# A change to a kernel

A Trainium2 kernel in raw Bass. Each change is traced through the code before it is run; then its result is given, and at the end why.

## The inputs

From the reference program:

~~~python
kernel_name = 'mk_conv_preact_d2_conv_nchw128_a2fc7b'
~~~

The reference program's inputs, by name, type and shape:

~~~text
x: float32 [16, 128, 64, 64]
L0_conv_w_conv: float32 [128, 128, 3, 3]
L0_conv_w_off: float32 [18, 128, 3, 3]
L0_conv_b_off: float32 [18]
L0_conv_w_mask: float32 [9, 128, 3, 3]
L0_conv_b_mask: float32 [9]
L1_conv_ln1_g: float32 [128]
L1_conv_ln1_b: float32 [128]
L1_conv_skip_scale: float32 [128]
L1_conv_skip_scale2: float32 [128]
L1_conv_ln2_g: float32 [128]
L1_conv_ln2_b: float32 [128]
L1_conv_in_proj_w: float32 [512, 128]
L1_conv_conv_w: float32 [256, 1, 3, 3]
L1_conv_conv_b: float32 [256]
L1_conv_x_proj_w: float32 [4, 40, 256]
L1_conv_dt_w: float32 [4, 256, 8]
L1_conv_dt_b: float32 [4, 256]
L1_conv_A_logs: float32 [1024, 16]
L1_conv_Ds: float32 [1024]
L1_conv_out_norm_g: float32 [256]
L1_conv_out_norm_b: float32 [256]
L1_conv_out_proj_w: float32 [128, 256]
L1_conv_cab_w1: float32 [42, 128, 3, 3]
L1_conv_cab_b1: float32 [42]
L1_conv_cab_w2: float32 [128, 42, 3, 3]
L1_conv_cab_b2: float32 [128]
L1_conv_ca_w1: float32 [4, 128, 1, 1]
L1_conv_ca_b1: float32 [4]
L1_conv_ca_w2: float32 [128, 4, 1, 1]
L1_conv_ca_b2: float32 [128]
~~~

## The kernel

This version passes the check below. Parts that the changes do not touch are left out, as marked.

~~~python
import numpy as np
from contextlib import ExitStack
import concourse.bass as bass
from concourse import mybir
from concourse.alu_op_type import AluOpType as ALU
F32 = mybir.dt.float32
I32 = mybir.dt.int32
ACT = mybir.ActivationFunctionType
AXIS = mybir.AxisListType
C = 128
H = W = 64
L = H * W
TAPS = 9
PH = H + 2
TY = H + 1
CELLS = TY * TY
CORNERS = 4
TILE = 128
TILES = L // TILE
GT = 3
GROUPS = TAPS // GT
NOFF = 2 * TAPS + TAPS
ROW = 512
CH = L // ROW
GROUP = 4
EPS = 1e-5
K = 4
N = 16
R = 8
DI = 2 * C
PB = K * N + K * R
PC = K * N
CM = C // 3
HALF = 64
CM2 = HALF + CM
PAIRS = 6
OB = 32
OFFS = 3 * OB
CS = C // 30
PART = 512
PARTS = L // PART
UNITS = K * PARTS
PW = PART // H
EXACT_ZERO = -104.0
LOG_MAX = 85.0
assert TILES == UNITS and PART == ROW
PACK = {}
def _pack(**widths):
    at = 0
    for name, width in widths.items():
        PACK[name] = (at, width)
        at += width
    return at
PACK_N = _pack(ident=128, group=128, woff=3 * OFFS, off_sum=NOFF, wconv=TAPS * C, in_proj=4 * C, proj_b=2 * PB, proj_c=2 * PC,
               out_proj=2 * C, ca1=CS, depthwise=TAPS, fast_rows=K, dt_b=K * 2, d_skip=K * 2,
               conv_b=2, out_g=2, out_b=2, ln1_g=1, ln1_b=1, ln2_g=1, ln2_b=1, skip=1, skip2=1, cab_b2=1, ca_b2=1)
SEED = dict(z_used=2, b_used=1, c_used=1, bc_used=1, unit_done=2, t_done=2, t_used=1, conv_done=1, image_done=1,
            oproj_done=1, tiles_done=1)
def build(nc, B, x_in, pack_in, grid_in, boff_in, convw_in, logs_in, dtw_in, cab1_in, cab2_in, ca2_in, cab1b_in, ca1b_in, out):
    ctx = ExitStack()
    with ctx:
        def sb(name, shape, dt=F32):
            return ctx.enter_context(nc.sbuf_tensor(name, shape, dt))
        table = nc.dram_tensor("cell_table", [CELLS, CORNERS * C], F32, kind="Internal").ap()
        table_v = table.rearrange("(y x) (c k) -> x y c k", y=TY, c=CORNERS)
        x1_dram = nc.dram_tensor("x1_dram", [B, C, L], F32, kind="Internal").ap()
        comb_dram = nc.dram_tensor("comb_dram", [C, TAPS * C], F32, kind="Internal").ap()
        pack = sb("pack", [128, PACK_N])
        def wt(name):
            at, width = PACK[name]
            return pack[:, at:at + width]
# ... lines 72 to 91 left out
        squeezed = sb("squeezed", [CS, 1])
        image = sb("image", [128, L])
        padded = sb("padded", [128, PH * PH])
        gathered = sb("gathered", [128, 2, GT, CORNERS * C])
        samples_t = sb("samples_t", [128, TAPS, TILE])
        weight4 = sb("weight4", [128, TILES * TAPS, CORNERS])
        index = sb("index", [128, TILES * TAPS], I32)
        index_now = sb("index_now", [128, 2, TAPS], I32)
        XS, PBC, ACC, SCR = 0, 2 * L, 4 * L, 6 * L
        arena = sb("arena", [128, SCR + (2 * 2 * 4 + 2) * PART])
        def carve(at, *shape):
            view = arena[0:shape[0], at:at + int(np.prod(shape[1:]))]
            if len(shape) == 3:
                view = view.rearrange("p (a b) -> p a b", a=shape[1])
            if len(shape) == 4:
                view = view.rearrange("p (a b c) -> p a b c", a=shape[1], b=shape[2])
            return view
        inner_x = carve(XS, 128, 2, L)
        proj_b = carve(PBC, PB, L)
        proj_c = carve(PBC + L, 128, L)
        acc = carve(ACC, 128, 2, L)
        scratch = carve(SCR, 128, 4, 4 * PART)
        step_x = carve(SCR + 16 * PART, 128, 2, PART)
        def bufs(par, j):
            s = scratch[:, 2 * par + j, :].rearrange("p (i n) -> p i n", i=4)
            return s[:, 0, :], s[:, 1, :], s[:, 2, :], s[:, 3, :], step_x[:, j, :]
        def both(par):
            s = [scratch[:, 2 * par:2 * par + 2, i * PART:(i + 1) * PART] for i in range(4)]
            return *s, step_x
        rows = carve(XS, PH, PH, C)
        offsets_t = carve(PBC + L, OFFS, L)
        x_tmp = carve(ACC, 128, L)
# ... lines 124 to 149 left out
        psum = ctx.enter_context(nc.psum_tensor("psum", [128, 8, ROW], F32))
        B_BANK, C_BANK, BC_BANK, Z_BANK, T_BANK, V_BANK = 0, 1, 2, 3, 5, 7
        names = """consts loaded logs_ready init_done comb_made stored comb_loaded waits_passed
            x_loaded x_again x1_saved x1_loaded cab_loaded
            stat_in group_mean norm_ready pad_ready trans_done rows_ready rows_zero table_ready
            offt_done offt_zero offt_ready off_ready mask_in mask_exp index_now_set pre_done
            weighted t_done t_used conv_done image_done tiles_done
            gn_in gn_mean gn_scale xg_ready mean_done centred_ready square_ready var_done scale_ready scaled_ready
            ln_ready inner_done inner_ready projected_zero proj_done proj_ready taps_done inner2_ready pb_done pb_copied pc_done pc_copied bc_made
            z_done z_used soft_ready step_ready flag_in flag_psum flag_set decay_ready decay_used
            b_done b_used c_done c_used bc_done bc_used unit_done
            omean_done ocentred osquare ovar_done oscale oscaled gate_done gate_ready gated oproj_done mixed_init
            mixed_ready hidden_zero hidden_done hidden_ready branch_done branch_ready branch_sum sq_done sq_ready
            se_done se_ready x1_added""".split()
        S = {n: ctx.enter_context(nc.semaphore(n)) for n in names}
        gather_done = [ctx.enter_context(nc.semaphore(f"gather_done_{u}")) for u in range(2)]
        early_done = [ctx.enter_context(nc.semaphore(f"early_done_{i}")) for i in range(2 * GROUPS)]
        flag_of = {"act": nc.scalar.alloc_register("fast_act"),
                   "v": nc.vector.alloc_register("fast_v"), "pe": nc.tensor.alloc_register("fast_pe")}
# ... lines 169 to 172 left out
        def wide(ap):
            return ap.rearrange("p (h w) -> p h w", w=W)
        def piece(ap, q):
            return ap[:, q * ROW:(q + 1) * ROW]
        def inner_rows(ap, q):
            return ap[:, 1 + 8 * q:9 + 8 * q, 1:1 + W]
        def tap_rows(ap, q, n):
            return ap[:, 8 * q + n // 3:8 * q + n // 3 + 8, n % 3:n % 3 + W]
        def part_of(ap, k, c):
            at = c if k < 2 else PARTS - 1 - c
            if k % 2 == 0:
                return ap[:, bass.ds(at * PART, PART)].rearrange("p (h w) -> p h w", w=W)
            return wide(ap)[:, :, bass.ds(at * PW, PW)]
        def local(ap, k):
            return ap.rearrange("p (h w) -> p h w", w=W if k % 2 == 0 else PW)
        def in_scan_order(ap, k):
            v = local(ap, k)
            return v if k % 2 == 0 else v.rearrange("p h w -> p w h")
        def linear(ap):
            return ap.rearrange("p (a b) -> p a b", b=W)
        def part2_of(ap, k, c):
            at = c if k < 2 else PARTS - 1 - c
            if k % 2 == 0:
                return ap[:, :, bass.ds(at * PART, PART)].rearrange("p j (h w) -> p j h w", w=W)
            return ap.rearrange("p j (h w) -> p j h w", w=W)[:, :, :, bass.ds(at * PW, PW)]
        def local2(ap, k):
            return ap.rearrange("p j (h w) -> p j h w", w=W if k % 2 == 0 else PW)
        def in_scan_order2(ap, k):
            v = local2(ap, k)
            return v if k % 2 == 0 else v.rearrange("p j h w -> p j w h")
        def linear2(ap):
            return ap.rearrange("p j (a b) -> p j a b", b=W)
        def spread(bank):
            return psum[:, bank:bank + 1, :].broadcast_to([128, 2, ROW])
        def own_wait(engine):
            engine.sem_inc(S["waits_passed"], 1)
        def walk(engine, unit):
            for k in range(K):
                def pair(h):
                    for par in range(2):
                        c = 2 * h + par
                        last = isinstance(c, int) and c == PARTS - 1
                        unit(k, c, par, (k, c + 1) if not last else (k + 1, 0) if k + 1 < K else None)
                if k == 0:
                    pair(0)
                with engine.Fori(1 if k == 0 else 0, PARTS // 2 - 1) as h:
                    pair(h)
                pair(PARTS // 2 - 1)
        def walk_tiles(engine, tile):
            tile(0, 0, True)
            tile(1, 1, True)
            with engine.Fori(1, TILES // 2 - 1) as h:
                for par in range(2):
                    tile(2 * h + par, par, True)
            tile(TILES - 2, 0, False)
            tile(TILES - 1, 1, False)
        def is_(t, number):
            return isinstance(t, int) and t == number
        def one_image(dram, a):
            return dram[bass.ds(a, 1), :, :].rearrange("b p l -> (b p) l")
# ... lines 233 to 242 left out
            def pre0(a):
                sp.dma_start(x_tmp, one_image(x_in, a)).then_inc(S["x_loaded"], 16)
                sp.dma_start(grid, grid_in).then_inc(S["x_loaded"], 16)
                sp.wait_ge(S["rows_ready"], (a + 1) * 16)
                own_wait(sp)
                sp.wait_ge(S["rows_zero"], a + 1)
                sp.wait_ge(S["tiles_done"], a + SEED["tiles_done"])
                own_wait(sp)
                for dy in range(2):
                    for dx in range(2):
                        sp.dma_start(table_v[:, :, 2 * dy + dx, :],
                                     rows[dx:dx + TY, dy:dy + TY, :]).then_inc(S["table_ready"], 16)
            def layer1(b, with_next):
                sp.wait_ge(S["scaled_ready"], b * 2 * CH + CH)
                own_wait(sp)
                sp.dma_start(comb.rearrange("p t d -> p (t d)"), comb_dram).then_inc(S["comb_loaded"], 16)
                sp.wait_ge(S["tiles_done"], b + 1 + SEED["tiles_done"])
                own_wait(sp)
                sp.dma_start(one_image(x1_dram, b), image[:, :]).then_inc(S["x1_saved"], 16)
                sp.wait_ge(S["x1_saved"], (b + 1) * 16)
                own_wait(sp)
                if with_next:
                    sp.wait_ge(S["xg_ready"], b + 1)
                    own_wait(sp)
                    sp.dma_start(image[:, :], one_image(x_in, b + 1)).then_inc(S["x_again"], 16)
                sp.wait_ge(S["unit_done"], (b + 1) * UNITS + SEED["unit_done"])
                own_wait(sp)
                sp.dma_start(x1, one_image(x1_dram, b)).then_inc(S["x1_loaded"], 16)
                sp.dma_start(cab1, cab1_in).then_inc(S["cab_loaded"], 16)
                sp.dma_start(cab2, cab2_in).then_inc(S["cab_loaded"], 16)
# ... lines 273 to 287 left out
        def _(act):
# ... lines 289 to 291 left out
            def exp_and_log():
                own_wait(act)
                act.preload_act_table_set("natural_log_exp_and_others")
            def inv_sqrt(dst, src, bias, scale=1.0):
                act.activation(dst, src, ACT.Ln, bias=bias, scale=scale)
                act.drain()
                return act.activation(dst, dst, ACT.Exp, scale=-0.5)
            def pixel_rows(a):
                exp_and_log()
                act.wait_ge(S["stat_in"], 2 * a + 2)
                inv_sqrt(stat[:, 3:4], stat[:, 1:2], eps[:, 0:1]).then_inc(S["norm_ready"], 1)
                for q in range(H // 4):
                    act.wait_ge(S["trans_done"], a * 16 + q + 1)
                    act.copy(rows[:, 1 + 4 * q:5 + 4 * q, :],
                             psum[0:PH, 2 + q % 2, :].rearrange("p (r k) -> p r k", r=4)).then_inc(S["rows_ready"], 1)
                act.wait_ge(S["offt_zero"], a + 1)
            def offsets(a, q):
                act.wait_ge(S["offt_done"], a * CH + q + 1)
                for i in range(3):
                    at = slice(i * OB, (i + 1) * OB)
                    to, of = (slice(1, W), slice(0, W), slice(0, W - 1))[i], (slice(0, W - 1), slice(0, W), slice(1, W))[i]
                    last = act.activation(wide(piece(offsets_t[at, :], q))[:, :, to], wide(psum[at, 4 + q % 2, :])[:, :, of],
                                          ACT.Identity, bias=boff[at, 0:1])
                last.then_inc(S["offt_ready"], 1)
            def mask_exp(a):
                act.wait_ge(S["mask_in"], a + 1)
                act.activation(mask, mask, ACT.Exp, scale=-1.0).then_inc(S["mask_exp"], 1)
            def evacuate(a, t, m):
                tile = a * TILES + t
                act.wait_ge(S["t_done"], tile * GROUPS + m + 1 + SEED["t_done"])
                if m == 0:
                    act.wait_ge(S["conv_done"], tile + SEED["conv_done"])
                act.copy(samples_t[:, m * GT:(m + 1) * GT, :],
                         psum[:, T_BANK + m % 2, 0:GT * TILE].rearrange("p (n k) -> p n k", n=GT)).then_inc(S["t_used"], 1)
            def soft(b, k, c, par, j):
                unit = (b * K + k) * PARTS + c
                e, l, sq, r, u = bufs(par, j)
                bias = wt("dt_b")[:, 2 * k + j:2 * k + j + 1]
                act.wait_ge(S["z_done"], 2 * unit + j + 1)
                act.wait_ge(S["unit_done"], unit - 1 + SEED["unit_done"])
                act.activation(e, psum[:, Z_BANK + j, :], ACT.Abs, bias=bias)
                act.activation(r, psum[:, Z_BANK + j, :], ACT.Relu, bias=bias).then_inc(S["z_used"], 1)
                act.drain()
                act.activation(e, e, ACT.Exp, scale=-1.0)
                act.drain()
                act.activation(l, e, ACT.Ln, bias=one[:, 0:1]).then_inc(S["soft_ready"], 1)
            def layer1(b, with_next):
# ... lines 339 to 346 left out
                    def into_padded(q):
                        act.wait_ge(S["scaled_ready"], base + q + 1)
                        act.activation(inner_rows(padded_v, q), wide(piece(src, q)), ACT.Identity,
                                       bias=bias).then_inc(S["ln_ready"], 1)
# ... lines 351 to 385 left out
                def unit_of(k, c, par, after):
                    unit = (b * K + k) * PARTS + c
                    t = k * PARTS + c
                    if with_next:
                        evacuate(b + 1, t, 0)
                    def decays(step, n, j):
                        e, l, sq, r, u = bufs(par, j)
                        act.wait_ge(S["step_ready"], 2 * unit + j + 1)
                        if not isinstance(step, int):
                            act.wait_ge(S["decay_used"], 2 * (unit * N + step) + j - 1)
                        act.activation(linear(e), in_scan_order(r, k), ACT.Exp, scale=decay[:, 2 * k + j, n]).then_inc(S["decay_ready"], 1)
                    for j in range(2):
                        decays(0, slice(0, 1), j)
                    if after:
                        soft(b, *after, 1 - par, 0)
                    if with_next:
                        evacuate(b + 1, t, 1)
                    if after:
                        soft(b, *after, 1 - par, 1)
                    act.wait_ge(S["flag_set"], unit + 1)
                    own_wait(act)
                    act.load(flag_of["act"], fast_i[0:1, par:par + 1])
                    with act.If_eq(flag_of["act"], DI):
                        act.drain().then_inc(S["decay_ready"], 2 * (N - 1))
                    with act.Else():
                        with act.Fori(1, N) as n:
                            for j in range(2):
                                decays(n, bass.ds(n, 1), j)
                    if with_next:
                        evacuate(b + 1, t, 2)
# ... lines 416 to 436 left out
                act.wait_ge(S["oscaled"], (b + 1) * CH)
                act.activation(mixed, x1, ACT.Identity, scale=gn[:, 4:5], bias=gn[:, 5:6]).then_inc(S["mixed_init"], 1)
                layer_norm(1, centred2, wt("ln2_b"))
                act.wait_ge(S["hidden_zero"], b + 1)
# ... lines 441 to 460 left out
            def prologue_tile(t, par, more):
                for m in range(GROUPS):
                    evacuate(0, t, m)
# ... lines 464 to 471 left out
        def _(pool):
# ... lines 473 to 479 left out
            def pre0(a):
                pool.memset(rows[:, 0:1, :], 0.0)
                pool.memset(rows[:, PH - 1:PH, :], 0.0).then_inc(S["rows_zero"], 1)
                pool.drain()
                pool.memset(wide(offsets_t[0:OB, :])[:, :, 0:1], 0.0)
                pool.drain()
                pool.memset(wide(offsets_t[2 * OB:3 * OB, :])[:, :, W - 1:W], 0.0).then_inc(S["offt_zero"], 1)
            def gather(a, t, par, m):
                if m == 0:
                    pool.wait_ge(S["index_now_set"], a * TILES + t + 1)
                    own_wait(pool)
                u = (par + m) % 2
                pool.wait_ge(S["t_done"], (a * TILES + t) * GROUPS + m - 1 + SEED["t_done"])
                own_wait(pool)
                for n in range(GT):
                    at = m * GT + n
                    pool.indirect_dma_start(gathered[:, u, n, :], None, table,
                                            bass.IndirectOffsetOnAxis(ap=index_now[:, par, at:at + 1], axis=0)
                                            ).then_inc(gather_done[u], 16)
            def first_gathers(a):
                pool.wait_ge(S["pre_done"], 2 * (a + 1))
                own_wait(pool)
                pool.wait_ge(S["table_ready"], (a + 1) * 64)
                own_wait(pool)
                for m in range(2):
                    gather(a, 0, 0, m)
            def layer1(b, with_next):
                def unit_of(k, c, par, after):
                    t = k * PARTS + c
                    gather(b + 1, t, par, 2)
                    if after:
                        gather(b + 1, t + 1, 1 - par, 0)
                        gather(b + 1, t + 1, 1 - par, 1)
                pool.wait_ge(S["off_ready"], (b + 2 if with_next else b + 1) * 2)
                own_wait(pool)
                pool.wait_ge(S["stored"], 16 * (b + 1))
                own_wait(pool)
                for edge in (projected_v[:, 0:1, :], projected_v[:, PH - 1:PH, :], projected_v[:, :, 0:1]):
                    pool.memset(edge, 0.0)
                    pool.drain()
                pool.memset(projected_v[:, :, PH - 1:PH], 0.0).then_inc(S["projected_zero"], 1)
                if with_next:
                    first_gathers(b + 1)
                if with_next:
                    walk(pool, unit_of)
                pool.wait_ge(S["gated"], (b + 1) * CH)
                own_wait(pool)
                pool.memset(hidden, 0.0).then_inc(S["hidden_zero"], 1)
            pool.wait_ge(S["stored"], 16)
            pre0(0)
            def gather_early(t, par):
                pool.wait_ge(S["index_now_set"], t + 1)
                own_wait(pool)
                for m in range(GROUPS):
                    if not isinstance(t, int):
                        pool.wait_ge(S["t_done"], (t - 2) * GROUPS + m + 1 + SEED["t_done"])
                        own_wait(pool)
                    u = par * GROUPS + m
                    for n in range(GT):
                        at = m * GT + n
                        pool.indirect_dma_start(early[:, u, n * CORNERS * C:(n + 1) * CORNERS * C], None, table,
                                                bass.IndirectOffsetOnAxis(ap=index_now[:, par, at:at + 1], axis=0)
                                                ).then_inc(early_done[u], 16)
            pool.wait_ge(S["pre_done"], 2)
            pool.wait_ge(S["table_ready"], 64)
            for par in range(2):
# ... lines 546 to 551 left out
                    pool.wait_ge(S["tiles_done"], b + 1 + SEED["tiles_done"])
# ... lines 553 to 559 left out
        def _(v):
# ... lines 561 to 587 left out
            def norm0(a):
                v.wait_ge(S["x_loaded"], 32 * (a + 1))
                group_norm(x_tmp, stat, a, "stat_in", "group_mean")
                v.wait_ge(S["norm_ready"], a + 1)
                v.tensor_scalar(padded_v[:, 1:1 + H, 1:1 + W], wide(x_tmp), stat[:, 0:1], stat[:, 3:4],
                                ALU.subtract, ALU.mult).then_inc(S["pad_ready"], 1)
            def places(a):
                half = TILES * TAPS // 2
                for u in range(2):
# ... lines 597 to 601 left out
                    last = v.tensor_copy(mask[:, u * half:(u + 1) * half].rearrange("p (t n) -> p t n", n=TAPS),
                                         pix[:, :, 2 * TAPS:NOFF])
                last.then_inc(S["mask_in"], 1)
                v.drain()
                v.tensor_scalar(cell, place, 0.0, float(H), ALU.max, ALU.min)
# ... lines 607 to 624 left out
                v.tensor_scalar(flat_h, flat_h, -1.0, 1.0, ALU.mult, ALU.add)
                v.wait_ge(S["mask_exp"], a + 1)
                v.tensor_scalar(mask, mask, 1.0, None, ALU.add)
                v.drain()
# ... lines 629 to 634 left out
                for dy in range(2):
                    for dx in range(2):
                        v.tensor_mul(weight4[:, :, 2 * dy + dx], ymask[:, dy, :], hat[:, dx, :, 1])
                indices(0, 0)
                v.drain().then_inc(S["pre_done"], 2)
            def indices(t, par):
                v.tensor_copy(index_now[:, par, :], index[:, bass.ds(t * TAPS, TAPS)]).then_inc(S["index_now_set"], 1)
            def weigh(a, t, par, m):
                u = (par + m) % 2
                v.wait_ge(gather_done[u], 16 * GT * (((a - 1) * TILES + t - par) * GROUPS // 2 + (GROUPS * par + m) // 2 + 1))
                own_wait(v)
                corners = gathered[:, u, :, :].rearrange("p n (c k) -> p (n c) k", k=C)
                w4 = weight4[:, bass.ds(t * TAPS + m * GT, GT), :].rearrange("p n (c o) -> p (n c) o", o=1)
                v.tensor_mul(corners, corners, w4.broadcast_to([128, GT * CORNERS, C])).then_inc(S["weighted"], 1)
            def add_tile(a, t):
                tile = a * TILES + t
                v.wait_ge(S["conv_done"], tile + 1 + SEED["conv_done"])
                own_wait(v)
                at = bass.ds(t * TILE, TILE)
                v.tensor_add(image[:, at], image[:, at], psum[:, V_BANK, 0:TILE]).then_inc(S["image_done"], 1)
            def layer1(b, with_next):
                if with_next:
# ... lines 657 to 664 left out
                def layer_norm(which, src, dst, g):
                    base = b * 2 * CH + which * CH
                    for s in range(CH + 1):
                        if s < CH:
                            v.wait_ge(S["mean_done"], base + s + 1)
                            v.tensor_sub(piece(dst, s), piece(src, s), psum[:, s % 2, :]).then_inc(S["centred_ready"], 1)
                        if s >= 1:
                            v.wait_ge(S["scale_ready"], base + s)
                            v.scalar_tensor_tensor(piece(dst, s - 1), piece(dst, s - 1), g, scales[:, (s - 1) % 2, :],
                                                   ALU.mult, ALU.mult).then_inc(S["scaled_ready"], 1)
# ... lines 675 to 692 left out
                def unit_of(k, c, par, after):
                    unit = (b * K + k) * PARTS + c
                    t = k * PARTS + c
                    if with_next:
                        if after:
                            indices(t + 1, 1 - par)
                        weigh(b + 1, t, par, 0)
                    e2, l2, sq2, r2, u2 = both(par)
                    v.wait_ge(S["soft_ready"], 2 * unit + 2)
                    v.scalar_tensor_tensor(sq2, e2, -2.0, e2, ALU.add, ALU.mult)
# ... lines 703 to 707 left out
                        v.tensor_tensor_reduce(out=r, in0=r, in1=sq, scale=1.0, scalar=3.0e38, op0=ALU.add, op1=ALU.min,
                                               accum_out=least[:, j:j + 1]).then_inc(S["step_ready"], 1)
                    v.drain()
                    v.tensor_mul(fast[:, :], least[:, :], decay_max[:, 2 * k:2 * k + 2])
                    v.tensor_mul(local2(u2, k), local2(r2, k), part2_of(inner_x, k, c))
                    v.drain()
                    v.tensor_scalar(fast[:, :], fast[:, :], EXACT_ZERO, None, ALU.is_lt).then_inc(S["flag_in"], 1)
                    if with_next:
                        if not is_(t, 0):
                            add_tile(b + 1, t - 1)
                        weigh(b + 1, t, par, 1)
                    def scans(step, n):
                        at = unit * N + step
                        first = isinstance(step, int)
                        v.wait_ge(S["b_done"], at + 1)
                        v.tensor_mul(linear2(l2), in_scan_order2(u2, k), in_scan_order2(spread(B_BANK), k)).then_inc(S["b_used"], 1)
                        v.drain()
                        for j in range(2):
                            e, l, sq, r, u = bufs(par, j)
                            o = slice(None) if k < 2 else slice(None, None, -1)
                            v.wait_ge(S["decay_ready"], 2 * at + j + 1)
                            if not first:
                                own_wait(v)
                            v.tensor_tensor_scan(l[:, o], e[:, o], l[:, o], state[:, j, n], ALU.mult, ALU.add).then_inc(S["decay_used"], 1)
                        v.drain()
                        v.wait_ge(S["c_done"], at + 1)
                        own_wait(v)
                        v.tensor_copy(state[:, :, n], l2[:, :, PART - 1:PART] if k < 2 else l2[:, :, 0:1])
                        v.tensor_mul(in_scan_order2(sq2, k), linear2(l2), in_scan_order2(spread(C_BANK), k)).then_inc(S["c_used"], 2)
                    def sums(term):
                        to = part2_of(acc, k, c)
                        v.tensor_add(to, to, local2(term, k))
                    scans(0, slice(0, 1))
                    v.wait_ge(S["flag_psum"], unit + 1)
                    v.tensor_copy(fast_i[:, par:par + 1], psum[0:1, V_BANK, 0:1]).then_inc(S["flag_set"], 1)
                    if with_next:
                        weigh(b + 1, t, par, 2)
                    v.drain()
                    sums(sq2)
                    v.wait_ge(S["flag_set"], unit + 1)
# ... lines 748 to 751 left out
                    with v.If_eq(flag_of["v"], DI):
                        v.drain().then_inc(S["b_used"], N - 1)
                        v.drain().then_inc(S["c_used"], 2 * (N - 1))
                        v.drain().then_inc(S["decay_used"], 2 * (N - 1))
                        v.tensor_mul(l2, u2, spread(BC_BANK)).then_inc(S["bc_used"], 1)
                        v.drain()
                        sums(l2)
                        v.drain().then_inc(S["unit_done"], 1)
                    with v.Else():
                        v.drain().then_inc(S["bc_used"], 1)
                        with v.Fori(1, N) as n:
                            scans(n, bass.ds(n, 1))
                            v.drain()
                            sums(sq2)
                            v.drain()
                        v.drain().then_inc(S["unit_done"], 1)
                    if after is None or after[0] != k:
                        v.memset(state[:, :, :], 0.0)
# ... lines 770 to 776 left out
                if with_next:
                    add_tile(b + 1, TILES - 1)
                    v.drain().then_inc(S["tiles_done"], 1)
                for s in range(CH + 1):
                    if s < CH:
# ... lines 782 to 813 left out
            def weigh_early(t, par, m):
                u = par * GROUPS + m
                v.wait_ge(early_done[u], 8 * GT * (t - par + 2))
                own_wait(v)
                corners = early[:, u, :].rearrange("p (n k) -> p n k", k=C)
                w4 = weight4[:, bass.ds(t * TAPS + m * GT, GT), :].rearrange("p n (c o) -> p (n c) o", o=1)
                v.tensor_mul(corners, corners, w4.broadcast_to([128, GT * CORNERS, C])).then_inc(S["weighted"], 1)
            def prologue_tile(t, par, more):
                weigh_early(t, par, 0)
                weigh_early(t, par, 1)
                if not is_(t, 0):
                    add_tile(0, t - 1)
                weigh_early(t, par, 2)
                if more:
                    indices(t + 2, par)
# ... lines 829 to 831 left out
            v.drain().then_inc(S["tiles_done"], 1)
# ... lines 833 to 837 left out
        def _(pe):
            pe.wait_ge(S["loaded"], 16 * 8)
            pe.wait_ge(S["consts"], 1)
            def pixel_rows(a):
                pe.wait_ge(S["stat_in"], 2 * a + 1)
                pe.matmul(psum[:, 7, 0:2], wt("group"), stat[:, 0:2], start=True, stop=True).then_inc(S["group_mean"], 1)
                pe.wait_ge(S["pad_ready"], a + 1)
                for q in range(H // 4):
                    if q >= 2:
                        pe.wait_ge(S["rows_ready"], a * 16 + q - 1)
                    for r in range(4):
                        y = 1 + 4 * q + r
                        last = pe.transpose(psum[0:PH, 2 + q % 2, r * C:(r + 1) * C], padded[:, y * PH:(y + 1) * PH], ident)
                    last.then_inc(S["trans_done"], 1)
            def offsets(a, q):
                if q >= 2:
                    pe.wait_ge(S["offt_ready"], a * CH + q - 1)
                for y in range(3):
                    last = pe.matmul(psum[0:OFFS, 4 + q % 2, :], wt("woff")[:, y * OFFS:(y + 1) * OFFS],
                                     tap_rows(padded_v, q, 3 * y + 1), start=y == 0, stop=y == 2)
                last.then_inc(S["offt_done"], 1)
            def offset_pixels(a):
                for t in range(TILES):
                    if t % 4 == 0:
                        pe.wait_ge(S["offt_ready"], a * CH + t // 4 + 1)
                        own_wait(pe)
                    last = pe.matmul(psum[:, t // 16, (t % 16) * NOFF:(t % 16 + 1) * NOFF], offsets_t[:, t * TILE:(t + 1) * TILE],
                                     wt("off_sum")[0:OFFS, :], start=True, stop=True)
                    if t % 16 == 15:
                        last.then_inc(S["off_ready"], 1)
            def turn(a, t, par, m, corners=None):
                corners = gathered[:, (par + m) % 2, :, :].rearrange("p n k -> p (n k)") if corners is None else corners
                group = (a * TILES + t) * GROUPS + m
                pe.wait_ge(S["weighted"], group + 1)
                own_wait(pe)
                pe.wait_ge(S["t_used"], group - (m > 0) + SEED["t_used"])
                own_wait(pe)
                for n in range(GT):
                    for q in range(CORNERS):
                        last = pe.matmul(psum[:, T_BANK + m % 2, n * TILE:(n + 1) * TILE],
                                         corners[:, (n * CORNERS + q) * C:(n * CORNERS + q + 1) * C], ident,
                                         start=q == 0, stop=q == CORNERS - 1)
                last.then_inc(S["t_done"], 1)
            def convolve(a, t):
                tile = a * TILES + t
                pe.wait_ge(S["t_used"], (tile + 1) * GROUPS + SEED["t_used"])
                pe.wait_ge(S["image_done"], tile + SEED["image_done"])
                for n in range(TAPS):
                    last = pe.matmul(psum[:, V_BANK, 0:TILE], wt("wconv")[:, n * C:(n + 1) * C], samples_t[:, n, :],
                                     start=n == 0, stop=n == TAPS - 1)
                last.then_inc(S["conv_done"], 1)
            def step_sizes(b, k, c, halves=range(2)):
                unit = (b * K + k) * PARTS + c
                for j in halves:
                    pe.wait_ge(S["z_used"], 2 * unit + j - 1 + SEED["z_used"])
                    own_wait(pe)
                    pe.matmul(psum[:, Z_BANK + j, :], dtw[:, k * DI + j * C:k * DI + (j + 1) * C],
                              part_of(proj_b, k, c), start=True, stop=True).then_inc(S["z_done"], 1)
            def layer1(b, with_next):
                if with_next:
                    pixel_rows(b + 1)
                pe.wait_ge(S["gn_in"], 2 * b + 1)
                pe.matmul(psum[:, 7, 0:2], wt("group"), gn[:, 0:2], start=True, stop=True).then_inc(S["gn_mean"], 1)
                pe.wait_ge(S["xg_ready"], b + 1)
                if with_next:
                    pe.wait_ge(S["rows_ready"], (b + 2) * 16)
                def layer_norm(which, src):
                    base = b * 2 * CH + which * CH
                    for s in range(CH + 1):
                        if s < CH:
                            if s >= 2:
                                pe.wait_ge(S["centred_ready"], base + s - 1)
                            pe.matmul(psum[:, s % 2, :], mean_c[:, :], piece(src, s), start=True, stop=True).then_inc(S["mean_done"], 1)
                        if s >= 1:
                            pe.wait_ge(S["square_ready"], base + s)
                            if s >= 3:
                                pe.wait_ge(S["scale_ready"], base + s - 2)
                            pe.matmul(psum[:, 2 + (s - 1) % 2, :], mean_c[:, :], squares[:, (s - 1) % 2, :], start=True, stop=True).then_inc(S["var_done"], 1)
                        if which == 0 and with_next and s < CH:
                            offsets(b + 1, s)
# ... lines 918 to 952 left out
                def unit_of(k, c, par, after):
                    unit = (b * K + k) * PARTS + c
                    def row_of(n):
                        return ident[0:PC, k * N + n:k * N + n + 1].broadcast_to([PC, 128])
                    def spread_b(step, n):
                        pe.wait_ge(S["b_used"], unit * N + step + SEED["b_used"])
                        own_wait(pe)
                        pe.matmul(psum[:, B_BANK, :], row_of(n), part_of(proj_b[0:PC, :], k, c), start=True, stop=True).then_inc(S["b_done"], 1)
                    def spread_c(step, n):
                        pe.wait_ge(S["c_used"], 2 * (unit * N + step) + SEED["c_used"])
                        own_wait(pe)
                        pe.matmul(psum[:, C_BANK, :], row_of(n), part_of(proj_c[0:PC, :], k, c), start=True, stop=True).then_inc(S["c_done"], 1)
                    t = k * PARTS + c
                    spread_b(0, 0)
                    if with_next:
                        if not is_(t, 0):
                            convolve(b + 1, t - 1)
                        turn(b + 1, t, par, 0)
                    spread_c(0, 0)
                    pe.wait_ge(S["bc_used"], unit + SEED["bc_used"])
                    own_wait(pe)
                    pe.matmul(psum[:, BC_BANK, :], wt("fast_rows")[:, k:k + 1].broadcast_to([128, 128]),
                              part_of(proj_c, k, c), start=True, stop=True).then_inc(S["bc_done"], 1)
                    if after:
                        step_sizes(b, *after, [0])
                    if with_next and not is_(t, 0):
                        pe.wait_ge(S["image_done"], (b + 1) * TILES + t + SEED["image_done"])
                        own_wait(pe)
                    pe.wait_ge(S["flag_in"], unit + 1)
                    for j in range(2):
                        last = pe.matmul(psum[0:1, V_BANK, 0:1], one[:, 0:1], fast[:, j:j + 1], start=j == 0, stop=j == 1)
                    last.then_inc(S["flag_psum"], 1)
                    if with_next:
                        turn(b + 1, t, par, 1)
                    if after:
                        step_sizes(b, *after, [1])
                    if with_next:
                        turn(b + 1, t, par, 2)
                    pe.wait_ge(S["flag_set"], unit + 1)
                    own_wait(pe)
                    pe.load(flag_of["pe"], fast_i[0:1, par:par + 1])
                    with pe.If_eq(flag_of["pe"], DI):
                        pe.drain().then_inc(S["b_done"], N - 1)
                        pe.drain().then_inc(S["c_done"], N - 1)
                    with pe.Else():
                        for n in range(1, N):
                            spread_b(n, n)
                            spread_c(n, n)
# ... lines 1001 to 1065 left out
            def prologue_tile(t, par, more):
                turn(0, t, par, 0, early[:, par * GROUPS, :])
                if not is_(t, 0):
                    convolve(0, t - 1)
                turn(0, t, par, 1, early[:, par * GROUPS + 1, :])
                turn(0, t, par, 2, early[:, par * GROUPS + 2, :])
# ... lines 1072 to 1090 left out
    def halves(m):
        return m.reshape(m.shape[0], 2, C).transpose(2, 1, 0).reshape(C, -1)
# ... lines 1093 to 1132 left out
def kernel(**inputs):
    import concourse.bacc as bacc
    from concourse.bass_utils import run_bass_kernel_spmd
    nc = bacc.Bacc("TRN2", target_bir_lowering=False, num_devices=1)
    arrays = layout(inputs)
    B = arrays["x"].shape[0]
    args = [nc.dram_tensor("in_" + k, v.shape, mybir.dt.from_np(v.dtype), kind="ExternalInput").ap() for k, v in arrays.items()]
    out = nc.dram_tensor("out0", (B, C, L), F32, kind="ExternalOutput").ap()
    build(nc, B, *args, out)
    r = run_bass_kernel_spmd(nc, [{"in_" + k: v for k, v in arrays.items()}], core_ids=[0])
    return r.results[0]["out0"].reshape(B, C, H, W)
~~~

## The check

Each version is built for the chip and then run in the instruction-level simulator with its race detector on. The run must end, and the outputs must be finite and agree with the reference within bounds. A version can fail by a data race, a semaphore race, a deadlock, NaN or inf, wrong values, a read of memory that it has not written, or a refusal by the build. The simulator fills memory that was never written with NaN and refuses most reads of bytes that still belong to an earlier tile.

## Change 1, to the kernel above

~~~diff
--- before.py
+++ after.py
@@ -40,6 +40,7 @@
 PART = 512
 PARTS = L // PART
 UNITS = K * PARTS
+BY_ACT = (2,)
 PW = PART // H
 EXACT_ZERO = -104.0
 LOG_MAX = 85.0
@@ -54,7 +55,7 @@
 PACK_N = _pack(ident=128, group=128, woff=3 * OFFS, off_sum=NOFF, wconv=TAPS * C, in_proj=4 * C, proj_b=2 * PB, proj_c=2 * PC,
                out_proj=2 * C, ca1=CS, depthwise=TAPS, fast_rows=K, dt_b=K * 2, d_skip=K * 2,
                conv_b=2, out_g=2, out_b=2, ln1_g=1, ln1_b=1, ln2_g=1, ln2_b=1, skip=1, skip2=1, cab_b2=1, ca_b2=1)
-SEED = dict(z_used=2, b_used=1, c_used=1, bc_used=1, unit_done=2, t_done=2, t_used=1, conv_done=1, image_done=1,
+SEED = dict(z_used=2, b_used=1, c_used=1, bc_used=1, unit_done=2, weighted_a=1, t_done=2, t_used=1, conv_done=1, image_done=1,
             oproj_done=1, tiles_done=1)
 def build(nc, B, x_in, pack_in, grid_in, boff_in, convw_in, logs_in, dtw_in, cab1_in, cab2_in, ca2_in, cab1b_in, ca1b_in, out):
     ctx = ExitStack()
@@ -92,13 +93,15 @@
         squeezed = sb("squeezed", [CS, 1])
         image = sb("image", [128, L])
         padded = sb("padded", [128, PH * PH])
-        gathered = sb("gathered", [128, 2, GT, CORNERS * C])
+        gathered01 = sb("gathered", [128, 2, GT * CORNERS * C])
         samples_t = sb("samples_t", [128, TAPS, TILE])
         weight4 = sb("weight4", [128, TILES * TAPS, CORNERS])
         index = sb("index", [128, TILES * TAPS], I32)
         index_now = sb("index_now", [128, 2, TAPS], I32)
+        weight_now = sb("weight_now", [128, 2, TAPS * CORNERS])
         XS, PBC, ACC, SCR = 0, 2 * L, 4 * L, 6 * L
-        arena = sb("arena", [128, SCR + (2 * 2 * 4 + 2) * PART])
+        GATHER2 = SCR + 16 * PART
+        arena = sb("arena", [128, GATHER2 + GT * CORNERS * C])
         def carve(at, *shape):
             view = arena[0:shape[0], at:at + int(np.prod(shape[1:]))]
             if len(shape) == 3:
@@ -110,14 +113,16 @@
         proj_b = carve(PBC, PB, L)
         proj_c = carve(PBC + L, 128, L)
         acc = carve(ACC, 128, 2, L)
-        scratch = carve(SCR, 128, 4, 4 * PART)
-        step_x = carve(SCR + 16 * PART, 128, 2, PART)
+        scratch = carve(SCR, 128, 4, 3 * PART)
+        term_x = carve(SCR + 12 * PART, 128, 2, PART)
+        step_x = carve(SCR + 14 * PART, 128, 2, PART)
+        gathered = [gathered01[:, 0, :], gathered01[:, 1, :], carve(GATHER2, 128, GT * CORNERS * C)]
         def bufs(par, j):
-            s = scratch[:, 2 * par + j, :].rearrange("p (i n) -> p i n", i=4)
-            return s[:, 0, :], s[:, 1, :], s[:, 2, :], s[:, 3, :], step_x[:, j, :]
+            s = scratch[:, 2 * par + j, :].rearrange("p (i n) -> p i n", i=3)
+            return s[:, 0, :], s[:, 1, :], term_x[:, j, :], s[:, 2, :], step_x[:, j, :]
         def both(par):
-            s = [scratch[:, 2 * par:2 * par + 2, i * PART:(i + 1) * PART] for i in range(4)]
-            return *s, step_x
+            e, l, r = [scratch[:, 2 * par:2 * par + 2, i * PART:(i + 1) * PART] for i in range(3)]
+            return e, l, term_x, r, step_x
         rows = carve(XS, PH, PH, C)
         offsets_t = carve(PBC + L, OFFS, L)
         x_tmp = carve(ACC, 128, L)
@@ -152,8 +157,8 @@
         names = """consts loaded logs_ready init_done comb_made stored comb_loaded waits_passed
             x_loaded x_again x1_saved x1_loaded cab_loaded
             stat_in group_mean norm_ready pad_ready trans_done rows_ready rows_zero table_ready
-            offt_done offt_zero offt_ready off_ready mask_in mask_exp index_now_set pre_done
-            weighted t_done t_used conv_done image_done tiles_done
+            offt_done offt_zero offt_ready off_ready mask_in mask_exp index_now_set weight_now_set pre_done
+            weighted weighted_v weighted_a t_done t_used conv_done image_done tiles_done
             gn_in gn_mean gn_scale xg_ready mean_done centred_ready square_ready var_done scale_ready scaled_ready
             ln_ready inner_done inner_ready projected_zero proj_done proj_ready taps_done inner2_ready pb_done pb_copied pc_done pc_copied bc_made
             z_done z_used soft_ready step_ready flag_in flag_psum flag_set decay_ready decay_used
@@ -162,7 +167,7 @@
             mixed_ready hidden_zero hidden_done hidden_ready branch_done branch_ready branch_sum sq_done sq_ready
             se_done se_ready x1_added""".split()
         S = {n: ctx.enter_context(nc.semaphore(n)) for n in names}
-        gather_done = [ctx.enter_context(nc.semaphore(f"gather_done_{u}")) for u in range(2)]
+        gather_done = [ctx.enter_context(nc.semaphore(f"gather_done_{m}")) for m in range(GROUPS)]
         early_done = [ctx.enter_context(nc.semaphore(f"early_done_{i}")) for i in range(2 * GROUPS)]
         flag_of = {"act": nc.scalar.alloc_register("fast_act"),
                    "v": nc.vector.alloc_register("fast_v"), "pe": nc.tensor.alloc_register("fast_pe")}
@@ -323,6 +328,17 @@
                     act.wait_ge(S["conv_done"], tile + SEED["conv_done"])
                 act.copy(samples_t[:, m * GT:(m + 1) * GT, :],
                          psum[:, T_BANK + m % 2, 0:GT * TILE].rearrange("p (n k) -> p n k", n=GT)).then_inc(S["t_used"], 1)
+            def weigh(a, t, par, m):
+                act.wait_ge(gather_done[m], 16 * GT * ((a - 1) * TILES + t + 1))
+                own_wait(act)
+                if m == BY_ACT[0]:
+                    act.wait_ge(S["weight_now_set"], (a - 1) * TILES + t + 1)
+                    own_wait(act)
+                for at in range(GT * CORNERS):
+                    corner = gathered[m][:, at * C:(at + 1) * C]
+                    first = m * GT * CORNERS + at
+                    last = act.activation(corner, corner, ACT.Identity, scale=weight_now[:, par, first:first + 1])
+                last.then_inc(S["weighted_a"], 1)
             def soft(b, k, c, par, j):
                 unit = (b * K + k) * PARTS + c
                 e, l, sq, r, u = bufs(par, j)
@@ -386,8 +402,8 @@
                 def unit_of(k, c, par, after):
                     unit = (b * K + k) * PARTS + c
                     t = k * PARTS + c
-                    if with_next:
-                        evacuate(b + 1, t, 0)
+                    if with_next and 1 in BY_ACT:
+                        weigh(b + 1, t, par, 1)
                     def decays(step, n, j):
                         e, l, sq, r, u = bufs(par, j)
                         act.wait_ge(S["step_ready"], 2 * unit + j + 1)
@@ -396,10 +412,13 @@
                         act.activation(linear(e), in_scan_order(r, k), ACT.Exp, scale=decay[:, 2 * k + j, n]).then_inc(S["decay_ready"], 1)
                     for j in range(2):
                         decays(0, slice(0, 1), j)
+                    if with_next:
+                        evacuate(b + 1, t, 0)
                     if after:
                         soft(b, *after, 1 - par, 0)
                     if with_next:
                         evacuate(b + 1, t, 1)
+                        weigh(b + 1, t, par, 2)
                     if after:
                         soft(b, *after, 1 - par, 1)
                     act.wait_ge(S["flag_set"], unit + 1)
@@ -488,28 +507,26 @@
                 if m == 0:
                     pool.wait_ge(S["index_now_set"], a * TILES + t + 1)
                     own_wait(pool)
-                u = (par + m) % 2
-                pool.wait_ge(S["t_done"], (a * TILES + t) * GROUPS + m - 1 + SEED["t_done"])
+                pool.wait_ge(S["t_done"], (a * TILES + t - 1) * GROUPS + m + 1 + SEED["t_done"])
                 own_wait(pool)
                 for n in range(GT):
                     at = m * GT + n
-                    pool.indirect_dma_start(gathered[:, u, n, :], None, table,
+                    pool.indirect_dma_start(gathered[m][:, n * CORNERS * C:(n + 1) * CORNERS * C], None, table,
                                             bass.IndirectOffsetOnAxis(ap=index_now[:, par, at:at + 1], axis=0)
-                                            ).then_inc(gather_done[u], 16)
+                                            ).then_inc(gather_done[m], 16)
             def first_gathers(a):
                 pool.wait_ge(S["pre_done"], 2 * (a + 1))
                 own_wait(pool)
                 pool.wait_ge(S["table_ready"], (a + 1) * 64)
                 own_wait(pool)
-                for m in range(2):
+                for m in range(GROUPS):
                     gather(a, 0, 0, m)
             def layer1(b, with_next):
                 def unit_of(k, c, par, after):
                     t = k * PARTS + c
-                    gather(b + 1, t, par, 2)
                     if after:
-                        gather(b + 1, t + 1, 1 - par, 0)
-                        gather(b + 1, t + 1, 1 - par, 1)
+                        for m in range(GROUPS):
+                            gather(b + 1, t + 1, 1 - par, m)
                 pool.wait_ge(S["off_ready"], (b + 2 if with_next else b + 1) * 2)
                 own_wait(pool)
                 pool.wait_ge(S["stored"], 16 * (b + 1))
@@ -635,17 +652,22 @@
                 for dy in range(2):
                     for dx in range(2):
                         v.tensor_mul(weight4[:, :, 2 * dy + dx], ymask[:, dy, :], hat[:, dx, :, 1])
+                v.drain()
                 indices(0, 0)
+                if not is_(a, 0):
+                    weights(0, 0)
                 v.drain().then_inc(S["pre_done"], 2)
             def indices(t, par):
                 v.tensor_copy(index_now[:, par, :], index[:, bass.ds(t * TAPS, TAPS)]).then_inc(S["index_now_set"], 1)
+            def weights(t, par):
+                v.tensor_copy(weight_now[:, par, :].rearrange("p (n c) -> p n c", c=CORNERS),
+                              weight4[:, bass.ds(t * TAPS, TAPS), :]).then_inc(S["weight_now_set"], 1)
             def weigh(a, t, par, m):
-                u = (par + m) % 2
-                v.wait_ge(gather_done[u], 16 * GT * (((a - 1) * TILES + t - par) * GROUPS // 2 + (GROUPS * par + m) // 2 + 1))
+                v.wait_ge(gather_done[m], 16 * GT * ((a - 1) * TILES + t + 1))
                 own_wait(v)
-                corners = gathered[:, u, :, :].rearrange("p n (c k) -> p (n c) k", k=C)
+                corners = gathered[m].rearrange("p (n k) -> p n k", k=C)
                 w4 = weight4[:, bass.ds(t * TAPS + m * GT, GT), :].rearrange("p n (c o) -> p (n c) o", o=1)
-                v.tensor_mul(corners, corners, w4.broadcast_to([128, GT * CORNERS, C])).then_inc(S["weighted"], 1)
+                v.tensor_mul(corners, corners, w4.broadcast_to([128, GT * CORNERS, C])).then_inc(S["weighted_v"], 1)
             def add_tile(a, t):
                 tile = a * TILES + t
                 v.wait_ge(S["conv_done"], tile + 1 + SEED["conv_done"])
@@ -694,8 +716,6 @@
                     unit = (b * K + k) * PARTS + c
                     t = k * PARTS + c
                     if with_next:
-                        if after:
-                            indices(t + 1, 1 - par)
                         weigh(b + 1, t, par, 0)
                     e2, l2, sq2, r2, u2 = both(par)
                     v.wait_ge(S["soft_ready"], 2 * unit + 2)
@@ -708,6 +728,11 @@
                         v.tensor_tensor_reduce(out=r, in0=r, in1=sq, scale=1.0, scalar=3.0e38, op0=ALU.add, op1=ALU.min,
                                                accum_out=least[:, j:j + 1]).then_inc(S["step_ready"], 1)
                     v.drain()
+                    if with_next and after:
+                        v.wait_ge(S["weighted_a"], (b * TILES + t) * len(BY_ACT) + SEED["weighted_a"])
+                        own_wait(v)
+                        indices(t + 1, 1 - par)
+                        weights(t + 1, 1 - par)
                     v.tensor_mul(fast[:, :], least[:, :], decay_max[:, 2 * k:2 * k + 2])
                     v.tensor_mul(local2(u2, k), local2(r2, k), part2_of(inner_x, k, c))
                     v.drain()
@@ -715,7 +740,8 @@
                     if with_next:
                         if not is_(t, 0):
                             add_tile(b + 1, t - 1)
-                        weigh(b + 1, t, par, 1)
+                        if 1 not in BY_ACT:
+                            weigh(b + 1, t, par, 1)
                     def scans(step, n):
                         at = unit * N + step
                         first = isinstance(step, int)
@@ -740,8 +766,6 @@
                     scans(0, slice(0, 1))
                     v.wait_ge(S["flag_psum"], unit + 1)
                     v.tensor_copy(fast_i[:, par:par + 1], psum[0:1, V_BANK, 0:1]).then_inc(S["flag_set"], 1)
-                    if with_next:
-                        weigh(b + 1, t, par, 2)
                     v.drain()
                     sums(sq2)
                     v.wait_ge(S["flag_set"], unit + 1)
@@ -866,17 +890,22 @@
                     if t % 16 == 15:
                         last.then_inc(S["off_ready"], 1)
             def turn(a, t, par, m, corners=None):
-                corners = gathered[:, (par + m) % 2, :, :].rearrange("p n k -> p (n k)") if corners is None else corners
                 group = (a * TILES + t) * GROUPS + m
-                pe.wait_ge(S["weighted"], group + 1)
+                if corners is not None:
+                    pe.wait_ge(S["weighted"], group + 1)
+                elif m in BY_ACT:
+                    pe.wait_ge(S["weighted_a"], ((a - 1) * TILES + t) * len(BY_ACT) + m - BY_ACT[0] + 1 + SEED["weighted_a"])
+                else:
+                    pe.wait_ge(S["weighted_v"], ((a - 1) * TILES + t) * (GROUPS - len(BY_ACT)) + m + 1)
                 own_wait(pe)
+                corners = gathered[m] if corners is None else corners
                 pe.wait_ge(S["t_used"], group - (m > 0) + SEED["t_used"])
                 own_wait(pe)
                 for n in range(GT):
                     for q in range(CORNERS):
                         last = pe.matmul(psum[:, T_BANK + m % 2, n * TILE:(n + 1) * TILE],
                                          corners[:, (n * CORNERS + q) * C:(n * CORNERS + q + 1) * C], ident,
-                                         start=q == 0, stop=q == CORNERS - 1)
+                                         start=q == 0, stop=q == CORNERS - 1, is_transpose=True)
                 last.then_inc(S["t_done"], 1)
             def convolve(a, t):
                 tile = a * TILES + t
~~~

### Trace

1. Hunks in order.
- `BY_ACT = (2,)`; SEED gains `weighted_a=1`.
- `gathered` becomes two SBUF slots plus a third at `GATHER2 = SCR + 16 * PART`. `weight_now` is new, and the arena grows.
- Scratch falls from 4 to 3 parts per (par, j). `term_x` replaces `sq` and `step_x` moves.
- New semaphores: `weight_now_set`, `weighted_v`, `weighted_a`; `gather_done` becomes one per m.
- ACT gains `weigh`, and `evacuate(...,0)` moves behind the first decays.
- Pool: all three gathers of t+1 are issued in unit t.
- V: a drain before `indices(0, 0)`, new `weights`, `indices` moves behind the step sizes, and the m=2 weigh goes.
- PE: `turn` waits on the new semaphores and its matmuls get `is_transpose=True`.

2. Arena layout. Scratch is 4*3*PART = 12 PART, `term_x` covers 12..14, `step_x` 14..16, and `GATHER2` starts at 16. The third slot is 3*4*128 = 1536 = 3 PART, ending at 19 PART, the arena's new end. No printed view of the steady loop overlaps. `both` slices i = 0..2 of width PART as `bufs` does, so e, l and r agree. Growth is 512*4 = 2048 bytes plus 36*2*4 = 288 for `weight_now`.

3. Space. Printed buffers before the change: pack about 11.4 KB, image 16384, padded 17424, gathered 12288, samples 4608, weight4 4608, index 1152, index_now 72, arena 33792*4 = 135168, together about 203 KB. About 208 KiB = 212992 bytes are usable, so roughly 9.8 KB remains for unprinted allocations plus 2336 new bytes. The total cannot be formed; this stays a modest risk.

4. Does one shared `term_x` race across parities? `soft` on ACT touches only e, l, r, and `decays` touches e and r. Only V writes or reads sq. Its last read in a unit is `sums(sq2)`, followed in both branches by `v.drain().then_inc(S["unit_done"], 1)` before the next unit's `scalar_tensor_tensor(sq2, ...)`. That drain closes it.

5. Gather counts. Image 1, t=0: `t_done >= (32+0-1)*3+m+1+2` = 96+m. The prologue leaves 2+96 = 98, and m=2 needs exactly 98, when every early turn is finished. t=1, m=0: 32*3+1+2 = 99, met by turn(1,0,m=0). t=31, m=2: 62*3+3+2 = 191, which is tile 62's last turn (2+189). Each slot is rewritten only after PE read it.

6. `gather_done[m]` rises 3*16 = 48 per tile. Wait: 48*(t+1) for a=1, giving 48 at t=0, 768 at t=15, 1536 at t=31. Could a later gather fill the count? Tile t+1's m gather waits for t_done of tile t, m, which follows the weigh that waited for all 48. Closed by the pool's new `t_done` wait.

7. Weigh counts. V: tile n adds 2, and PE waits 2n+m+1 for m=0,1: 1, 2 at n=0; 63, 64 at n=31. ACT: value after tile n is 1+n+1, and PE waits n*1+2-2+1+1 = n+2. They agree, provided SEED entries are applied. The application is left out, and every other SEED name is treated alike in what is printed. The prologue passes `corners`, so it keeps `weighted`, which `weigh_early` still increments.

8. `weight_now`. Layout is n*4+c; ACT reads `first = m*12+at`, 24..35 for m=2, within 36. The slot's corner at n*4+q matches PE's index and the gather's n*512. Writer before first read: `weights(0, 0)` in places(1), behind the new drain of `weight4`; count 1 meets ACT's wait 0+0+1. Then `weights(t+1, 1-par)` for t=0..30 gives 32 per image, and t=31 waits 32.

9. Can V overwrite `weight_now[1-par]` or `index_now[1-par]` early? These belonged to tile t-1. V waits `weighted_a >= b*32+t+1`: at t=0 value 1 is the seed, at t=1 value 2 is tile 0, at t=30 value 31 is tile 29. ACT's weigh of t-1 itself waited for its m=2 gather, and V waited for m=0 and m=1. So all index reads and scale reads are over. For a later image, `weights(0,0)` follows `add_tile(b + 1, TILES - 1)`, whose `conv_done` lies behind all turns.

10. Is there a cycle? Unit t: V weighs m=0, needs `soft_ready` from ACT's unit t-1, gives `step_ready`, and waits for `weighted_a` of t-1. ACT did that before `soft(...,1)` of the same unit, so it is already met. ACT does decays(0), then evacuate 0, which needs turn 0; PE reaches turn 0 after convolve(t-1), whose `t_used` comes from ACT's previous evacuate 2. V's `scans(0)` needs decays (now before evacuate 0) and `c_done`, behind turn 0 only. `flag_psum` needs `flag_in` and add_tile(t-1), both earlier on V. Turn 1 needs V's weigh 1, issued before scans. ACT's evacuate 1 follows, then weigh 2, with indices set by V in unit t-1. PE then does step size 1 and turn 2, whose `t_used` needs evacuate 0. ACT waits `flag_set` after soft 1, which needs `z_done` j=1, issued before turn 2. Nothing points back. At t=31, `after` is None and the pool issues nothing further.

11. Operands on ACT. Identity with a `[128,1]` SBUF scale is what ACTIVATE takes, and in place on 128 columns it is elementwise. Twelve instructions touch disjoint columns and the last signals; the Trainium skill's PSUM page states that ScalarE is strict FIFO. Identity is already used under the same table set.

12. Does `is_transpose=True` still sum four corners? The stationary operand is the data and the moving operand is `ident`, matching out = in.T @ identity in the Trainium skill's TensorE page. Data and PSUM are both fp32. The PSUM page limits "never accumulates" to 1- and 2-byte elements, and says an fp32 transpose did set the written bit. So q=0 sets bits in its 128 columns and q=1..3 should add. n=1's start clears the bank's bits, but group n=0 is finished by then, and its data remain. The output is 3*128 = 384 columns, in one bank. How the simulator adds in this mode is not stated outright, so this is the main value risk.

13. Other users of the third slot. It is live from `first_gathers(b+1)`, during the layer's preamble, to turn(31, 2), which `unit_done` does not order: V can signal unit 31's `unit_done` from `bc_done` before turn 2, and SP then loads `x1`, `cab1`, `cab2`. Whether these, `comb`, `squares` or `early` lie at or beyond SCR+16*PART is in left-out lines. `early`, six slots of 1536, would be covered by the 98 wait of step 5 if it lies there. The rest cannot be judged.

14. Weighing. All printed counts, buffers and orders close. The riskiest new access is PE's accumulating transposes; the narrow 1- and 2-byte limit closes them for fp32. Next come the unprinted carves over the third slot and SBUF space. The forecast is a pass, with wrong values or a race in the arena as the likely alternatives.

Verdict before the run: it passes the check (chance of passing: 69 in 100).

### Result

The version passed the check. It also gave the right result on a Trainium2 chip.

## Why change 1 passed

A near version failed with a data race:

~~~text
RaceCondition: Single-core race (core 0)
READ(weight4) without proper synchronization with prior op WRITE(weight4) which is DVE instruction #271, but this READ is only synchronized with DVE instructions through #270.
Prior Instruction I-6121 : DVE TensorTensor out=[dt.float32@weight4_set:[[1152, 128], [4, 288]]] in=[dt.float32@arena_set+26016:[[34304, 128], [1, 288]], dt.float32@arena_set+24577:[[34304, 128], [2, 288]]] op=AluOpType.mult 
Current Instruction I-6126 : DVE TensorCopy out=[dt.float32@weight_now_set:[[72, 128], [1, 36]]] in=[dt.float32@weight4_set:[[1152, 128], [1, 36]]]  update:S[weight_now_set]++1
~~~

From that version to this one:

~~~diff
--- before.py
+++ after.py
@@ -56,5 +56,5 @@
                out_proj=2 * C, ca1=CS, depthwise=TAPS, fast_rows=K, dt_b=K * 2, d_skip=K * 2,
                conv_b=2, out_g=2, out_b=2, ln1_g=1, ln1_b=1, ln2_g=1, ln2_b=1, skip=1, skip2=1, cab_b2=1, ca_b2=1)
-SEED = dict(z_used=2, b_used=1, c_used=1, bc_used=1, unit_done=2, t_done=2, t_used=1, conv_done=1, image_done=1,
+SEED = dict(z_used=2, b_used=1, c_used=1, bc_used=1, unit_done=2, weighted_a=1, t_done=2, t_used=1, conv_done=1, image_done=1,
             oproj_done=1, tiles_done=1)
 def build(nc, B, x_in, pack_in, grid_in, boff_in, convw_in, logs_in, dtw_in, cab1_in, cab2_in, ca2_in, cab1b_in, ca1b_in, out):
@@ -653,4 +653,5 @@
                     for dx in range(2):
                         v.tensor_mul(weight4[:, :, 2 * dy + dx], ymask[:, dy, :], hat[:, dx, :, 1])
+                v.drain()
                 indices(0, 0)
                 if not is_(a, 0):
@@ -716,7 +717,4 @@
                     t = k * PARTS + c
                     if with_next:
-                        if after:
-                            indices(t + 1, 1 - par)
-                            weights(t + 1, 1 - par)
                         weigh(b + 1, t, par, 0)
                     e2, l2, sq2, r2, u2 = both(par)
@@ -731,4 +729,9 @@
                                                accum_out=least[:, j:j + 1]).then_inc(S["step_ready"], 1)
                     v.drain()
+                    if with_next and after:
+                        v.wait_ge(S["weighted_a"], (b * TILES + t) * len(BY_ACT) + SEED["weighted_a"])
+                        own_wait(v)
+                        indices(t + 1, 1 - par)
+                        weights(t + 1, 1 - par)
                     v.tensor_mul(fast[:, :], least[:, :], decay_max[:, 2 * k:2 * k + 2])
                     v.tensor_mul(local2(u2, k), local2(r2, k), part2_of(inner_x, k, c))
@@ -892,5 +895,5 @@
                     pe.wait_ge(S["weighted"], group + 1)
                 elif m in BY_ACT:
-                    pe.wait_ge(S["weighted_a"], ((a - 1) * TILES + t) * len(BY_ACT) + m - BY_ACT[0] + 1)
+                    pe.wait_ge(S["weighted_a"], ((a - 1) * TILES + t) * len(BY_ACT) + m - BY_ACT[0] + 1 + SEED["weighted_a"])
                 else:
                     pe.wait_ge(S["weighted_v"], ((a - 1) * TILES + t) * (GROUPS - len(BY_ACT)) + m + 1)
~~~

In `places`, `weights(0, 0)` makes a new read of `weight4` on the Vector engine, two instructions after the last `v.tensor_mul(weight4[:, :, 2 * dy + dx], ...)` writes it. The added `v.drain()` before `indices(0, 0)` keeps this right. The near version lacks that drain, and its message names this hazard with the first of the four multiplies: I-6121 writes `weight4` at offset 0 with step 4 (`dy` = `dx` = 0) and is DVE instruction #271, while the copy into `weight_now`, I-6126, is synchronised only through #270.

The deciding rule comes from the message: program order on the Vector engine does not order a read after a write. The Trainium skill's VectorE page agrees that same-engine reads can be stale. It also says one intervening Vector operation removed the staleness it measured, and `indices(0, 0)` stood between even the last multiply and the copy here. Harm on a chip from the near version is therefore unclear, and not run.

A second risk is reuse of `weight_now[1-par]`, which ACT read for tile t-1. V now waits `weighted_a >= b*32 + t + 1` before `weights(t + 1, 1 - par)`. At b=0, t=1 this is 2, the seed plus tile 0, and PE's wait is raised by the same seed. The near version wrote at unit start without this wait. Its message does not show that hazard, and no run isolates it.

The trace in hindsight. The forecast was right. Step 8 decided it: it placed `weights(0, 0)` "behind the new drain of `weight4`", and step 9 closed the reuse. Recounted: 98 for the m=2 gather at t=0, 191 at t=31, 48*(t+1) on `gather_done`, n+2 on `weighted_a`, and 36 weights per slot. Step 14 ranked the transposes highest, while the near version broke at `weight4`. Steps 3 and 13 rested on left-out allocations and carves, step 7 on the unprinted seeding, and step 9's later-image claim on the unprinted place of `places`. The build and both runs settle the space, the seeding and the transpose sums for this case; the simulator reported no race for the third slot.

To carry over. When a copy of a table is added on the engine that has just computed it, look for a drain or a semaphore wait between the last write and the copy. Then look for a wait on the other engine's reads before each slot of the copy is rewritten.
